# A change to a kernel

A Trainium2 kernel in Tile. Each change is traced through the code before it is run; then its result is given, and at the end why.

## The inputs

The reference program's inputs, by name, type and shape:

~~~text
x: float32 [64, 128, 128]
ctx_768: float32 [64, 77, 96]
L0_xattn_w_q: float32 [128, 1024]
L0_xattn_w_kv: float32 [96, 2048]
L0_xattn_w_out: float32 [1024, 128]
L0_xattn_b_out: float32 [128]
L0_ffn_router_w: float32 [8, 128]
L0_ffn_w1: float32 [8, 176, 128]
L0_ffn_w2: float32 [8, 128, 176]
L0_ffn_w3: float32 [8, 176, 128]
L0_ffn_sw1: float32 [176, 128]
L0_ffn_sw2: float32 [128, 176]
L0_ffn_sw3: float32 [176, 128]
~~~

## The kernel

This version passes the check below. Parts that the changes do not touch are left out, as marked.

~~~python
from contextlib import ExitStack
import concourse.bass as bass
import concourse.tile as tile
from concourse import mybir
from concourse._compat import with_exitstack
from concourse.masks import make_identity
F32 = mybir.dt.float32
BF16 = mybir.dt.bfloat16
I32 = mybir.dt.int32
AF = mybir.ActivationFunctionType
ALU = mybir.AluOpType
AX = mybir.AxisListType
B, NQ, D = 64, 128, 128
NKV, DC = 77, 96
KM, KS = 64, 16
KR = NKV - KM
KP = 2 * NKV
NH, HD = 16, 64
INNER = NH * HD
NT = 10
E, I = 8, 176
IR = I - 128
HI = 64 + IR
W1, W3, WR, W2F, W2R, WALL = 0, 128, 256, 256 + HI, 384 + HI, 512 + HI
G = 4
NG = B // G
SETS = (9, 5, 2)
LATE = 3
SUMS = 2
KEPT = 10
QUAD = 4
def n_blocks(n):
    return 2 * n * G * NQ // 128 + E - 1
def n_quads(n):
    return -(-n_blocks(n) // QUAD)
T = G * NQ
EPS = 1e-5
AHEAD = 2
NAT = 2
NHR = 2
NX1 = 3
DW = D + 2
NOWHERE = -1.0
LEAST = 2.0**-126
SCALE = HD ** -0.5
# ... lines 46 to 63 left out
):
    nc = tc.nc
    PSUM = bass.MemoryType.PSUM
    const = ctx.enter_context(tc.tile_pool(name="const", bufs=1))
    grp = ctx.enter_context(tc.tile_pool(name="grp", bufs=2))
    dram = ctx.enter_context(tc.tile_pool(name="dram", bufs=1, space=bass.MemoryType.DRAM))
    small = ctx.enter_context(tc.tile_pool(name="small", bufs=3))
    ps_s = ctx.enter_context(tc.tile_pool(name="ps_s", bufs=1, space=PSUM))
    ps_g = ctx.enter_context(tc.tile_pool(name="ps_g", bufs=6, space=PSUM))
    bat = ctx.enter_context(tc.tile_pool(name="bat", bufs=2))
    ffn = ctx.enter_context(tc.tile_pool(name="ffn", bufs=2))
    per_set = ctx.enter_context(tc.tile_pool(name="per_set", bufs=2))
    def weights_of(engine, w, q, n, name):
        to = ffn.tile([128, WALL], F32, tag="w", name=f"{name}_{q}", bufs=2 * QUAD)
        to = to[:, : 4 * n].rearrange("p (m d) -> p m d", d=n)
        engine.dma_start(out=to, in_=w[:, 4 * q : 4 * (q + 1), :])
        return to
# ... lines 81 to 84 left out
    mhalf = const.tile([128, G], F32, name="mhalf")
    nc.gpsimd.memset(mhalf, -0.5)
    nc.scalar.activation(small.tile([128, G], F32, tag="shift", name="first_exp"), mhalf, AF.Exp)
    def load_keys(g):
        cT = grp.tile([DC, G, NKV], F32, tag="cT", name=f"cT_{g}", bufs=2)
        nc.sync.dma_start(out=cT, in_=ctxT[:, g * G : (g + 1) * G, :])
        return cT
    def load_inputs(g):
        xg = grp.tile([128, G, D], F32, tag="xg", name=f"xg_{g}", bufs=2)
        nc.sync.dma_start(out=xg, in_=x[g])
        return xg
    def load_first_keys(g):
        cM = grp.tile([DC, G // 2, 3 * KM], F32, tag="cM", name=f"cM_{g}", bufs=2)
        nc.sync.dma_start(out=cM, in_=ctxM[:, g * G // 2 : (g + 1) * G // 2, :])
        return cM
    def load_transposed(g):
        xgT = grp.tile([D, T], F32, tag="xgT", name=f"xgT_{g}", bufs=2)
        nc.sync.dma_start(
            out=xgT.rearrange("d (b t) -> d b t", t=NQ), in_=xT[:, g * G : (g + 1) * G, :]
        )
        return xgT
    def load_last_keys(g):
        cR = grp.tile([DC, 2 * G * KS], F32, tag="cR", name=f"cR_{g}", bufs=1)
        nc.sync.dma_start(out=cR.rearrange("c (b k) -> c b k", k=KS), in_=ctxR[:, g * G : (g + 2) * G, :])
        return cR
# ... lines 110 to 116 left out
    bo_sb = const.tile([128, D], F32, name="bo_sb")
    rw_sb = const.tile([D, E], F32, name="rw_sb")
    wsh_sb = const.tile([128, WALL], F32, name="wsh_sb")
    wx_sb = const.tile([128, E, WALL], F32, name="wx_sb")
# ... lines 121 to 123 left out
    def load_expert(e):
        nc.sync.dma_start(out=wx_sb[:, e, :], in_=wx[e * 128 : (e + 1) * 128, :])
    def keys_room(name):
        return grp.tile([D, QUAD * WALL], F32, tag="kx", name=name)
    ident = const.tile([128, 128], F32, name="ident")
    make_identity(nc, ident)
    ats = []
    for i in range(NAT):
        a = const.tile([128, 8 * (KM + KS)], F32, name=f"at_{i}")
        nc.gpsimd.memset(a[:, 8 * (KM + KR) :], 0.0)
        ats.append(a)
    most = max(SETS)
    rows = most * T + 128
    nb = QUAD * n_quads(most)
    rank = const.tile([128, G, E], F32, name="rank")
    upto = const.tile([128, E, E], F32, name="upto")
    first_row = const.tile([128, E], F32, name="first_row")
    block_no = const.tile([128, nb], F32, name="block_no")
    block_row = const.tile([128, nb], F32, name="block_row")
    ones = const.tile([128, 128], BF16, name="ones")
    before = const.tile([128, 128], BF16, name="before")
    dest = const.tile([128, 2 * G], F32, name="dest")
    hrs = [const.tile([128, T], F32, name=f"hr_{i}") for i in range(NHR)]
    nobody = const.tile([128, DW], F32, name="nobody")
    def iota(to, pattern, base, step):
        nc.gpsimd.iota(to, pattern, base=base, channel_multiplier=step, allow_small_or_imprecise_dtypes=True)
    def more_constants():
        for e in range(E):
            nc.gpsimd.memset(rank[:, :, e : e + 1], float(E - e))
        nc.gpsimd.memset(upto, 0.0)
        for e in range(E):
            nc.gpsimd.memset(upto[:, e, : e + 1], 1.0)
            nc.gpsimd.memset(first_row[:, e : e + 1], float(e * rows))
        iota(block_no, [[1, nb]], 0, 0)
        iota(block_row, [[128, nb]], 0, 1)
        nc.gpsimd.memset(ones, 1.0)
        nc.gpsimd.affine_select(before, ones, [[1, 128]], ALU.is_gt, 0.0, base=0, channel_multiplier=-1)
        iota(dest, [[1, 2 * G]], nb * 128, 2 * G)
        for h in hrs:
            nc.gpsimd.memset(h, 0.0)
        nc.gpsimd.memset(nobody, 0.0)
        nc.gpsimd.memset(nobody[:, D : D + 1], NOWHERE)
        for to in sent:
            nc.sync.dma_start(out=to[E * rows :, :], in_=nobody)
    sent = [dram.tile([E * rows + 128, DW], F32, name=f"sent_{i}") for i in range(len(SETS))]
    answers = [dram.tile([most * 2 * T + nb * 128, D], F32, name=f"answers_{i}") for i in range(len(SETS))]
    last_values = [dram.tile([128, NH * D], F32, name=f"last_values_{i}") for i in range(NG // 2)]
    parked = [dram.tile([128, G, D], F32, name=f"parked_{g}") for g in range(NG)]
    wkq_sb = const.tile([DC, NH, D], F32, name="wkq_sb")
    wvo_sb = const.tile([DC, NH, D], F32, name="wvo_sb")
    def bank(name, p=128):
        return ps_g.tile([128, 512], F32, tag="g", name=name)[:p]
    def folded(q, left, right, name):
        pws = [bank(f"{name}_{q}_{odd}", DC) for odd in range(2)]
        for m in range(4):
            for odd in range(2):
                half = slice(HD * odd, HD * (odd + 1))
                nc.tensor.matmul(
                    pws[odd][:, m * D : (m + 1) * D],
                    left[q][half, m, :],
                    right[q][half, m, :],
                    start=True,
                    stop=True,
                )
        return [(slice(8 * q + odd, 8 * (q + 1), 2), pw.rearrange("p (h d) -> p h d", d=D)) for odd, pw in enumerate(pws)]
    def centre(q):
        w = wq[q]
        mean = small.tile([128, 4], F32, tag="wmean", name=f"wmean_{q}", bufs=2)
        nc.vector.tensor_reduce(mean, w, AX.X, ALU.add)
        nc.vector.tensor_scalar(mean, mean, 1.0 / D, None, ALU.mult)
        nc.vector.tensor_tensor(
            w, w, mean.rearrange("p (m o) -> p m o", o=1).broadcast_to([128, 4, D]), ALU.subtract
        )
    def fold_keys(q):
        for hs, pw in folded(q, wk, wq, "pwq"):
            if q == 0:
                nc.scalar.mul(wkq_sb[:, hs, :], pw, SCALE)
            else:
                nc.vector.tensor_scalar(wkq_sb[:, hs, :], pw, SCALE, None, ALU.mult)
    def warm(n):
        pi = bank("pi")
        for _ in range(n):
            nc.tensor.matmul(pi[:, :128], ident, ident, start=True, stop=True)
    def fold_values(q):
        for hs, pw in folded(q, wv, wo, "pwv"):
            nc.scalar.copy(wvo_sb[:, hs, :], pw)
    class Norm:
        def __init__(self, name, src):
            self.name, self.src = name, src
        def stats(self):
            st = small.tile([128, G, 6], F32, tag="st", name=f"st_{self.name}")
            self.mv = small.tile([128, G, 2], F32, tag="mv", name=f"mv_{self.name}")
            for b in range(G):
                nc.vector.bn_stats(st[:, b, :], self.src[:, b, :])
            for b in range(G):
                nc.vector.bn_aggr(self.mv[:, b, :], st[:, b, :])
            ve = small.tile([128, G], F32, tag="ve", name=f"ve_{self.name}")
            nc.vector.tensor_scalar(ve, self.mv[:, :, 1], EPS, None, ALU.add)
            self.rs = small.tile([128, G], F32, tag="rs", name=f"rs_{self.name}")
            nc.gpsimd.tensor_tensor(self.rs, ve, mhalf, ALU.pow)
        def scale(self, to):
            self.to = to
            shift = small.tile([128, G], F32, tag="shift", name=f"shift_{self.name}")
            nc.vector.scalar_tensor_tensor(shift, self.mv[:, :, 0], -1.0, self.rs, ALU.mult, ALU.mult)
            for b in range(G):
                nc.scalar.activation(
                    to[:, b, :],
                    self.src[:, b, :],
                    AF.Identity,
                    scale=self.rs[:, b : b + 1],
                    bias=shift[:, b : b + 1],
                )
        def transposed(self, tag):
            pt = bank(f"pxT_{self.name}")
            for b in range(G):
                nc.tensor.transpose(pt[:, b * 128 : (b + 1) * 128], self.to[:, b, :], ident)
            xT = grp.tile([D, T], F32, tag=tag, name=f"{tag}_{self.name}", bufs=LATE)
            nc.scalar.copy(xT, pt)
            return xT
    def over_keys(a, n=NKV):
        return a.rearrange("p r (j o) -> p r j o", o=1).broadcast_to([128, 2, 4, n])
    class Attention:
        def __init__(self, g):
            self.g = g
            self.xg, self.cT = inputs.pop(g), contexts.pop(g)
            self.xgT = transposed.pop(g)
            self.norm = Norm(f"a{g}", self.xg)
            self.kx, self.vo, self.aT, self.sc, self.at = {}, {}, {}, {}, {}
        def residual(self):
            self.x1 = grp.tile([128, G, D], F32, tag="x1", name=f"x1_{self.g}", bufs=NX1)
            nc.gpsimd.tensor_tensor(
                self.x1, self.xg, bo_sb.rearrange("p (o d) -> p o d", o=1).broadcast_to([128, G, D]), ALU.add
            )
# ... lines 257 to 270 left out
        def scores(self, b, t):
# ... lines 272 to 274 left out
            ps = ps_s.tile([128, 2, 512], F32, tag="s", name=f"ps_{n}")
# ... lines 276 to 285 left out
            mx = small.tile([128, 2, 4], F32, tag="mx", name=f"mx_{n}")
            nc.vector.tensor_reduce(mx, sc, AX.X, ALU.max)
            self.sc[b, t] = at = bat.tile([128, 2, 4, NKV], F32, tag="sc", name=f"sc_{n}")
            nc.vector.tensor_tensor(at, sc, over_keys(mx), ALU.subtract)
        def exps(self, b, t):
            at = self.sc[b, t]
            nc.scalar.activation(at, at, AF.Exp, scale=self.norm.rs[:, b : b + 1])
        def weights(self, b, t):
            n = f"{self.g}_{b}_{t}"
            at = self.sc.pop((b, t))
            sm = small.tile([128, 2, 4], F32, tag="sm", name=f"sm_{n}")
            nc.vector.tensor_reduce(sm, at, AX.X, ALU.add)
            ri = small.tile([128, 2, 4], F32, tag="ri", name=f"ri_{n}")
            nc.vector.reciprocal(ri, sm)
            self.at[b, t] = to = ats[(2 * (self.g * G + b) + t) % NAT]
            main = to[:, : 8 * KM].rearrange("p (j r k) -> p r j k", r=2, j=4)
            if b % 2:
                for r in range(2):
                    nc.gpsimd.tensor_tensor(main[:, 1 - r], at[:, r, :, :KM], over_keys(ri, KM)[:, r], ALU.mult)
            else:
                nc.gpsimd.tensor_tensor(main, at[:, :, :, :KM], over_keys(ri, KM), ALU.mult)
            rest = to[:, 8 * KM : 8 * NKV].rearrange("p (k r j) -> p r j k", r=2, j=4)
            nc.gpsimd.tensor_tensor(rest, at[:, :, :, KM:], over_keys(ri, KR), ALU.mult)
        def values(self, p, i):
            bs = (2 * p, 2 * p + 1)
            if i == 0:
                for b in bs:
                    self.vo[b] = bat.tile([128, NT, D], F32, tag="vo", name=f"vo_{self.g}_{b}", bufs=4)
# ... lines 314 to 326 left out
            for half, b in enumerate(bs[::-1] if r else bs):
                rows = slice(KM * half, KM * (half + 1))
                nc.scalar.copy(self.vo[b][rows, 4 * t : 4 * (t + 1), :], pv[rows].rearrange("p (m d) -> p m d", d=D))
        def transposes(self, b, t):
            n = f"{self.g}_{b}_{t}"
            if t == 0:
                self.aT[b] = bat.tile([128, NT, NQ], F32, tag="aT", name=f"aT_{self.g}_{b}")
            aT = self.aT[b]
            keys = self.at.pop((b, t))
            for i, m in enumerate((4, 1)):
                pa = bank(f"pa_{n}_{i}")
                for j in range(m):
                    c = 512 * i + 128 * j
                    nc.tensor.transpose(pa[:, j * NQ : (j + 1) * NQ], keys[:, c : c + 128], ident)
                first = 8 + t if i else 4 * t
                dst = aT[:, first : first + m, :].rearrange("p m q -> p (m q)")
                nc.scalar.copy(dst, pa[:, : m * NQ])
        def out(self, b):
            vo, aT = self.vo.pop(b), self.aT.pop(b)
            py = bank(f"py_{self.g}_{b}")
            for m in range(NT):
                nc.tensor.matmul(py[:, :D], aT[:, m, :], vo[:, m, :], start=(m == 0), stop=(m == NT - 1))
            nc.vector.tensor_tensor(self.x1[:, b, :], py[:, :D], self.x1[:, b, :], ALU.add)
    def comparisons(name):
        return small.tile([128, max(T, E * nb)], F32, tag="c", name=name, bufs=1)
    def values_of_last(g, i, to=None):
        pn = bank(f"pn_{g}_{i}")
        nc.tensor.matmul(
            pn,
            last_keys[g],
            wvo_sb.rearrange("c (t s) d -> c s t d", t=2)[:, 2 * i : 2 * (i + 1)],
            start=True,
            stop=True,
        )
        vn = to or comparisons(f"vn_{g}_{i}")[:, :T]
        nc.scalar.copy(vn, pn)
        nc.scalar.dma_start(out=last_values[g // 2][:, T * i : T * (i + 1)], in_=vn)
    def wide(a, shape):
        return a.rearrange("p (b o) -> p b o", o=1).broadcast_to(shape)
    def tops(a, shape):
        return a.rearrange("p (o e) -> p o e", o=1).broadcast_to(shape)
    class Set:
        def __init__(self, i, start):
            self.i, self.start, self.n = i, start, SETS[i]
            self.quads = n_quads(self.n)
            self.count = None
            self.scatters = []
            self.answered = []
    hr_no = [0]
    def gated(name, up, silu=False, n=T):
        p1 = bank(f"p1_{name}")
        up(p1, W1, 128)
        p3 = bank(f"p3_{name}")
        up(p3, W3, 128)
        a = ffn.tile([128, T], F32, tag="a", name=f"a_{name}")
        h = ffn.tile([128, T], F32, tag="h", name=f"h_{name}", bufs=3)
        of = slice(0, n)
        if silu:
            nc.scalar.activation(a[:, of], p1[:, of], AF.Silu)
            nc.vector.scalar_tensor_tensor(h[:, of], a[:, of], 2.0, p3[:, of], ALU.mult, ALU.mult)
        else:
            nc.scalar.activation(a[:, of], p1[:, of], AF.Tanh, scale=0.5)
            u = ffn.tile([128, T], F32, tag="u", name=f"u_{name}")
            nc.vector.scalar_tensor_tensor(u[:, of], a[:, of], 1.0, p1[:, of], ALU.add, ALU.mult)
            nc.vector.tensor_tensor(h[:, of], u[:, of], p3[:, of], ALU.mult)
        return h
    def gated_rest(name, up, silu=False, n=T):
        pr = bank(f"ph_{name}")
        up(pr, WR, HI)
        a = ffn.tile([128, T], F32, tag="a", name=f"ar_{name}")
        hr = hrs[hr_no[0] % NHR]
        hr_no[0] += 1
        of = slice(0, n)
        if silu:
            nc.scalar.activation(a[64:HI, of], pr[:IR, of], AF.Silu)
            nc.vector.scalar_tensor_tensor(hr[:IR, of], a[64:HI, of], 2.0, pr[64:HI, of], ALU.mult, ALU.mult)
        else:
            nc.scalar.activation(a[:IR, of], pr[:IR, of], AF.Tanh, scale=0.5)
            u = ffn.tile([128, T], F32, tag="u", name=f"ur_{name}")
            nc.vector.scalar_tensor_tensor(u[64:HI, of], a[:IR, of], 1.0, pr[:IR, of], ALU.add, ALU.mult)
            nc.vector.tensor_tensor(hr[:IR, of], u[64:HI, of], pr[64:HI, of], ALU.mult)
        return hr
    class Router:
        def __init__(self, g, st, x1):
            self.g, self.st, self.x1 = g, st, x1
            self.j = g - st.start
            self.norm = Norm(f"f{g}", x1)
        def t3(self, tag):
            return small.tile([128, G, E], F32, tag=tag, name=f"{tag}_{self.g}", bufs=1)
        def t2(self, tag):
            return small.tile([128, G], F32, tag=tag, name=f"{tag}_{self.g}", bufs=1)
        def stats(self):
            self.norm.stats()
        def normed(self):
            self.pay = grp.tile([128, 2, G, DW], F32, tag="pay", name=f"pay_{self.g}", bufs=1)
            self.norm.scale(self.pay[:, 0, :, :D])
        def transpose(self):
            self.x2T = self.norm.transposed("x2T")
            nc.scalar.copy(self.pay[:, 1, :, :D], self.pay[:, 0, :, :D])
        def logits(self):
            pl = bank(f"pl_{self.g}")
            for b in range(G):
                nc.tensor.matmul(
                    pl[:, b * E : (b + 1) * E], self.x2T[:, b * NQ : (b + 1) * NQ], rw_sb, start=True, stop=True
                )
            self.lg = lg = self.t3("lg")
            nc.vector.tensor_copy(lg.rearrange("p b e -> p (b e)"), pl[:, : G * E])
            m = self.t2("gm")
            nc.vector.tensor_reduce(m, lg, AX.X, ALU.max)
            self.sc = sc = self.t3("gsc")
            nc.vector.tensor_tensor(sc, lg, wide(m, sc.shape), ALU.subtract)
            nc.scalar.activation(sc, sc, AF.Exp)
        def first_max(self, src, k):
            mk = self.t2(f"gm{k}")
            nc.vector.tensor_reduce(mk, src, AX.X, ALU.max)
            eq = self.t3("geq")
            nc.vector.tensor_tensor(eq, src, wide(mk, src.shape), ALU.is_equal)
            nc.vector.tensor_tensor(eq, eq, rank, ALU.mult)
            ik = self.t2(f"gi{k}")
            nc.vector.tensor_reduce(ik, eq, AX.X, ALU.max)
            nc.vector.tensor_tensor(self.oh[:, k], eq, wide(ik, src.shape), ALU.is_equal)
        def choose(self):
            sc = self.sc
            s = self.t2("gs")
            nc.vector.tensor_reduce(s, sc, AX.X, ALU.add)
            ri = self.t2("gri")
            nc.vector.reciprocal(ri, s)
            nc.vector.tensor_tensor(sc, sc, wide(ri, sc.shape), ALU.mult)
            nc.vector.scalar_tensor_tensor(sc, sc, LEAST, sc, ALU.is_ge, ALU.mult)
            self.oh = small.tile([128, 2, G, E], F32, tag="oh", name=f"oh_{self.g}", bufs=1)
            self.first_max(sc, 0)
        def choose_second(self):
            rest = self.t3("grest")
            nc.vector.scalar_tensor_tensor(rest, self.oh[:, 0], -2.0, self.sc, ALU.mult, ALU.add)
            self.first_max(rest, 1)
            self.sel = small.tile([128, G, E], BF16, tag="sel", name=f"sel_{self.g}", bufs=2)
            nc.vector.tensor_tensor(self.sel, self.oh[:, 0], self.oh[:, 1], ALU.add)
        def place(self):
# ... lines 465 to 483 left out
            pos = small.tile([128, 2 * G], F32, tag="pos", name=f"pos_{g}", bufs=1)
            for src, to, by in ((at, pos, 1.0), (self.lg, self.pay[:, :, :, D + 1].rearrange("p c b -> p c b"), 0.5)):
                m = small.tile([128, 2, G, E], F32, tag="picked", name=f"picked_{g}", bufs=2)
# ... lines 487 to 492 left out
            self.row = small.tile([128, 2 * G], I32, tag="row", name=f"row_{g}", bufs=2)
            nc.vector.tensor_copy(self.row, pos)
            nc.vector.tensor_scalar(
                self.pay[:, :, :, D], dest.rearrange("p (c b) -> p c b", c=2), float(2 * T * j), None, ALU.add
            )
            count = small.tile([128, E], BF16, tag="count", name=f"count_{g}", bufs=2)
            part = small.tile([128, E], F32, tag="part", name=f"part_{g}", bufs=1)
            nc.vector.tensor_reduce(part, sel.rearrange("p b e -> p e b"), AX.X, ALU.add)
            if j:
                nc.vector.tensor_tensor(count, part, st.count, ALU.add)
            else:
                nc.vector.tensor_copy(count, part)
            st.count = count
        def send(self, c, b):
            st = self.st
            i = c * G + b
            ins = nc.gpsimd.indirect_dma_start(
                out=sent[st.i],
                out_offset=bass.IndirectOffsetOnAxis(ap=self.row[:, i : i + 1], axis=0),
                in_=self.pay[:, c, b, :],
                in_offset=None,
            )
            for other in st.scatters:
                tc.declare_no_dep(ins.ins, other.ins, reason="rows of their own")
            st.scatters.append(ins)
        def up(self, to, c, m):
            nc.tensor.matmul(to[:m], wsh_sb[:, c : c + m], self.x2T, start=True, stop=True)
        def shared_up(self, silu=False):
            self.h = gated(f"s{self.g}", self.up, silu)
        def shared_rest(self, silu=False):
            self.hr = gated_rest(f"s{self.g}", self.up, silu)
        def shared_down(self):
            py = bank(f"pf_{self.g}")
            for b in range(G):
                ts = slice(b * NQ, (b + 1) * NQ)
                nc.tensor.matmul(py[:, ts], self.h[:, ts], wsh_sb[:, W2F:W2R], start=True, stop=False)
                nc.tensor.matmul(py[:, ts], self.hr[:, ts], wsh_sb[:, W2R:], start=False, stop=True)
            x1f = self.x1.rearrange("p b d -> p (b d)")
            nc.vector.scalar_tensor_tensor(x1f, py, 0.5, x1f, ALU.mult, ALU.add)
        def park(self):
            nc.sync.dma_start(out=parked[self.g], in_=self.x1)
    def values(a, most, engine=mybir.EngineType.SP):
        return nc.values_load_multi_w_load_instructions(
            a,
            engines=[engine],
            min_val=0,
            max_val=most,
            skip_runtime_bounds_check_because="counts and tables lie in this range whatever the inputs",
        )[1]
    def tables(st):
        n = st.i
        nq = QUAD * st.quads
        pc = bank(f"pc_{n}")[:, :E]
        nc.tensor.matmul(pc, ones, st.count, start=True, stop=True)
        def t(tag, *shape):
            return small.tile([128, *shape], F32, tag=tag, name=f"{tag}_{n}", bufs=1)
        cnt = t("cnt", E)
        nc.vector.tensor_copy(cnt, pc)
        end = small.tile([128, E], I32, tag="end", name=f"end_{n}", bufs=1)
        nc.vector.tensor_tensor(end, cnt, first_row, ALU.add)
        ends = values(end[0:1, : E // 2], E * rows - 128) + values(end[0:1, E // 2 :], E * rows - 128)
        for r0 in ends:
            ins = nc.sync.dma_start(out=sent[n][bass.ds(r0, 128), :], in_=nobody)
            for other in st.scatters:
                tc.declare_no_dep(ins.ins, other.ins, reason="rows of their own")
            st.scatters.append(ins)
        nj = st.n * G
        def c(n, m):
            to = comparisons(f"c_{st.i}_{n}_{m}")
            return to[:, : n * m].rearrange("p (n m) -> p n m", m=m)
        c1 = c(E, nj)
        nc.vector.tensor_tensor(c1, wide(cnt, c1.shape), tops(block_row[:, :nj], c1.shape), ALU.is_gt)
        blocks = t("blocks", E)
        nc.vector.tensor_reduce(blocks, c1, AX.X, ALU.add)
        c2 = c(E, E)
        nc.vector.tensor_tensor(c2, upto, tops(blocks, c2.shape), ALU.mult)
        last = t("last", E)
        nc.vector.tensor_reduce(last, c2, AX.X, ALU.add)
        c3 = c(nq, E)
        nc.vector.tensor_tensor(c3, wide(block_no[:, :nq], c3.shape), tops(last, c3.shape), ALU.is_ge)
        ex = t("ex", nq)
        nc.vector.tensor_reduce(ex, c3, AX.X, ALU.add)
        nc.vector.tensor_tensor(c3, c3, tops(blocks, c3.shape), ALU.mult)
        done = t("done", nq)
        nc.vector.tensor_reduce(done, c3, AX.X, ALU.add)
        r = t("r", nq)
        nc.vector.scalar_tensor_tensor(r, done, -128.0, block_row[:, :nq], ALU.mult, ALU.add)
        nc.vector.scalar_tensor_tensor(r, ex, float(rows), r, ALU.mult, ALU.add)
        st.from_row = per_set.tile([128, nq], I32, tag="from_row", name=f"from_row_{n}")
        nc.vector.tensor_scalar(st.from_row, r, float(E * rows), None, ALU.min)
        st.w_row = per_set.tile([128, nq], I32, tag="w_row", name=f"w_row_{n}")
        nc.vector.tensor_scalar(st.w_row, ex, float(E - 1), None, ALU.min)
    class Quad:
        def __init__(self, st, q):
            self.st, self.q, self.name = st, q, f"{st.i}_{q}"
            self.n = min(QUAD, n_blocks(st.n) - QUAD * q)
        def load(self):
            st = self.st
            self.xb = ffn.tile([128, QUAD, DW], F32, tag="xb", name=f"xb_{self.name}", bufs=4)
            froms = values(st.from_row[0:1, QUAD * self.q : QUAD * self.q + self.n], E * rows)
            for j in range(self.n):
                ins = nc.sync.dma_start(out=self.xb[:, j, :], in_=sent[st.i][bass.ds(froms[j], 128), :])
                for other in st.scatters:
                    tc.add_manual_dep(
                        ins.ins,
                        other.ins.name,
                        mybir.DependencyInfo(mybir.DependencyClass.Sync, mybir.DependencyReason.DATA),
                        reason="rows of this block",
                    )
        def weights(self, room=None):
            self.w = []
            half = QUAD // 2
            for k, (engine, copy) in enumerate(
                ((mybir.EngineType.Activation, nc.scalar.copy), (mybir.EngineType.DVE, nc.vector.tensor_copy))
            ):
                first = QUAD * self.q + half * k
                n = min(half, self.n - half * k)
                for j, e in enumerate(values(self.st.w_row[0:1, first : first + n], E - 1, engine)):
                    if room is None:
                        w = ffn.tile([128, WALL], F32, tag="w", name=f"w_{self.name}_{half * k + j}", bufs=2 * QUAD)
                    else:
                        w = room[:, (half * k + j) * WALL : (half * k + j + 1) * WALL]
                    copy(w, wx_sb[:, bass.ds(e, 1), :].rearrange("p o w -> p (o w)"))
                    self.w.append(w)
        def transpose(self):
            pt = bank(f"pt_{self.name}")
            for j in range(self.n):
                nc.tensor.transpose(pt[:, j * 128 : (j + 1) * 128], self.xb[:, j, :D], ident)
            self.xT = ffn.tile([D, T], F32, tag="xT", name=f"xT_{self.name}")
            nc.scalar.copy(self.xT[:, : self.n * 128], pt[:, : self.n * 128])
        def up(self, to, c, m):
            for j in range(self.n):
                ts = slice(j * 128, (j + 1) * 128)
                nc.tensor.matmul(to[:m, ts], self.w[j][:, c : c + m], self.xT[:, ts], start=True, stop=True)
        def first(self, silu=False):
            self.h = gated(self.name, self.up, silu, self.n * 128)
        def rest(self, silu=False):
            self.hr = gated_rest(self.name, self.up, silu, self.n * 128)
        def down(self, room=None):
            py = bank(f"pq_{self.name}")
            for j in range(self.n):
                ts = slice(j * 128, (j + 1) * 128)
                nc.tensor.matmul(py[:, ts], self.h[:, ts], self.w[j][:, W2F:W2R], start=True, stop=False)
                nc.tensor.matmul(py[:, ts], self.hr[:, ts], self.w[j][:, W2R:], start=False, stop=True)
            self.to = small.tile([128, QUAD], I32, tag="to", name=f"to_{self.name}")
            first, n = QUAD * self.q, self.n
            nc.vector.tensor_tensor(self.to[:, :n], self.xb[:, :n, D], block_row[:, first : first + n], ALU.max)
            self.y = ffn.tile([128, QUAD, D], F32, tag="y", name=f"y_{self.name}") if room is None else room
            for j in range(n):
                nc.scalar.mul(self.y[:, j, :], py[:, j * 128 : (j + 1) * 128], self.xb[:, j, D + 1 : D + 2])
        def answer(self, j):
            st = self.st
            ins = nc.gpsimd.indirect_dma_start(
                out=answers[st.i],
                out_offset=bass.IndirectOffsetOnAxis(ap=self.to[:, j : j + 1], axis=0),
                in_=self.y[:, j, :],
                in_offset=None,
            )
            for other in st.answered:
                tc.declare_no_dep(ins.ins, other.ins, reason="rows of their own")
            st.answered.append(ins)
    class Combine:
        def __init__(self, st, j, queue=nc.sync, routers=None):
            self.st, self.j, self.queue, self.routers = st, j, queue, routers
            self.g = st.start + j
        def load(self, ended=False):
            st, j = self.st, self.j
            if ended:
                room = bat.tile([128, NT, D], F32, tag="vo", name=f"ya_{st.i}_{j}", bufs=4)
                self.answers = room[:, : 2 * G].rearrange("p (c b) d -> p c b d", c=2)
            else:
                self.answers = ffn.tile([128, 2, G, D], F32, tag="ya", name=f"ya_{st.i}_{j}", bufs=3)
            if self.routers is None:
                if ended and j % 2:
                    self.x1 = grp.tile([128, G, D], F32, tag="xg", name=f"yx_{st.i}_{j}", bufs=2)
                else:
                    self.x1 = ffn.tile([128, G, D], F32, tag="yx", name=f"yx_{st.i}_{j}", bufs=2)
                self.queue.dma_start(out=self.x1, in_=parked[self.g])
            else:
                self.x1 = self.routers[self.g].x1
            self.queue.dma_start(
# ... lines 674 to 677 left out
            )
        def add(self):
            for c in range(2):
                nc.vector.tensor_tensor(self.x1, self.x1, self.answers[:, c], ALU.add)
        def store(self):
            g = self.g
            self.queue.dma_start(out=out[g], in_=self.x1)
    units = [(g, b, t) for g in range(NG) for b in range(G) for t in range(2)]
    plan = {}
    def at(when, *steps):
        plan.setdefault(when, []).extend(steps)
# ... lines 689 to 691 left out
    def attention_of(g):
        if g not in atts:
            atts[g] = Attention(g)
        return atts[g]
    def stats(g):
        attention_of(g).norm.stats()
    def residual(g):
        attention_of(g).residual()
    def pairs(step, n, k):
        pair, i = divmod(k, n)
        g, p = divmod(pair, G // 2)
        if g < NG:
            getattr(attention_of(g), step)(p, i)
    def keys(k):
        pairs("keys", 8, k)
    def values_of_first(k):
        pairs("values", 4, k)
    def load_group(g):
        contexts[g] = load_keys(g)
        inputs[g] = load_inputs(g)
    def load_first_keys_of(g):
        first_keys[g] = load_first_keys(g)
    def load_last_keys_of(g):
        last_keys[g] = load_last_keys(g)
    def load_transposed_group(g):
        transposed[g] = load_transposed(g)
    for g in range(NG):
        p = 16 * g
        for k in range(p, p + 16):
            at(k, lambda k=k: keys(k + 12))
        if g + 1 < NG:
            if g + 2 < NG:
                at(p + 5, lambda g=g: load_group(g + 2))
                at(p + 12, lambda g=g: load_transposed_group(g + 2))
            at(p + 2, lambda g=g: stats(g + 1))
            at(p + 3, lambda g=g: load_first_keys_of(g + 1))
            at(p + 12, lambda g=g: residual(g + 1))
            if g % 2:
                at(p - 8, lambda g=g: load_last_keys_of(g + 1))
                for i in range(4):
                    at(p + 2 + 2 * i, lambda g=g, i=i: values_of_last(g + 1, i))
    def route(g, step, *args):
        if g not in routers:
            routers[g] = Router(g, next(s for s in sets if s.start <= g < s.start + s.n), atts[g].x1)
        getattr(routers[g], step)(*args)
    def routing(g, p, *steps):
        for k, step in steps:
            at(p + k, lambda step=step: route(g, step))
    g = 0
    for i, n in enumerate(SETS):
        sets.append(Set(i, g))
        g += n
    assert g == NG
    for g in range(NG - 1):
        p = 16 * (g + 1)
        routing(g, p, (0, "stats"), (1, "normed"), (3, "transpose"), (4, "logits"), (5, "choose"), (6, "choose_second"))
    for st in sets:
        for g in range(st.start, min(st.start + st.n, NG - 1)):
            p = 16 * (g + 1)
            routing(g, p, (8, "place"))
            if g < NG - LATE:
                routing(g, p, (11, "shared_up"), (12, "shared_rest"), (14, "shared_down"), (17, "park"))
            for k in range(4):
                for c in range(2):
                    at(p + 9 + k, lambda g=g, c=c, b=k: routers[g].send(c, b))
    end = 16 * NG
    for st in sets[:-1]:
        p = 16 * (st.start + st.n)
        at(p + 10, lambda st=st: tables(st))
        st.ready = p + 16
    for g in range(2, 2 + E):
        at(16 * g + 8, lambda e=g - 2: load_expert(e))
    kept = []
    for st, after in zip(sets, sets[1:]):
        quads = [Quad(st, q) for q in range(st.quads)]
        until = after.ready - 8 if after is not sets[-1] else end - 4
        if after is sets[-1]:
            quads, kept = quads[:-KEPT], quads[-KEPT:]
        for q, quad in enumerate(quads):
            p = st.ready + (until - st.ready) * q // (len(quads) - 1)
            at(p - 3, quad.load)
            at(p - 1, quad.weights)
            at(p, quad.transpose)
            at(p + 1, quad.first)
            at(p + 2, quad.rest)
            at(p + 4, quad.down)
            for j in range(quad.n):
                at(p + 5 + j // 2, lambda quad=quad, j=j: quad.answer(j))
        if after is not sets[-1]:
            for j in range(SUMS):
                c = Combine(st, j)
                at(p + 7 + 7 * j, c.load)
                at(p + 10 + 7 * j, c.add)
                at(p + 11 + 7 * j, c.store)
    before_last, last_set = sets[-2:]
    steps = ("load", "weights", "transpose", "first", "rest", "down", "answer")
    def job_of(quad, n):
        job = {k: getattr(quad, k) for k in steps}
        if n % 4 > 1:
            job["weights"] = lambda: quad.weights(keys_room(f"w_{quad.name}"))
        if n > 2:
            job["first"] = lambda: quad.first(silu=True)
            job["rest"] = lambda: quad.rest(silu=True)
        if n % 2:
            job["down"] = lambda: quad.down(bat.tile([128, NT, NQ], F32, tag="aT", name=f"y_{quad.name}")[:, :QUAD, :])
        job["answer"] = lambda: [quad.answer(j) for j in range(quad.n)]
        return job
    def last(step, *args):
        return lambda: route(NG - 1, step, *args)
    blocks = [job_of(quad, n) for n, quad in enumerate(kept + [Quad(last_set, q) for q in range(last_set.quads)])]
    def shared(g):
        job = {
            "first": lambda: route(g, "shared_up", True),
            "rest": lambda: route(g, "shared_rest", True),
            "down": lambda: route(g, "shared_down"),
        }
        if g < last_set.start:
            job["answer"] = lambda: route(g, "park")
        return job
    late = [shared(g) for g in range(NG - LATE, NG)]
    jobs = blocks[:KEPT] + late[:-2] + blocks[KEPT:] + late[-2:]
    passes = len(jobs)
    ahead_of = {
        1: [last("normed")],
        2: [last("transpose")],
        3: [last("choose")],
        4: [last("place")],
        5: [last("send", c, b) for b in range(G) for c in range(2)],
        7: [lambda: tables(last_set)],
    }
    within = {2: [last("logits")], 3: [last("choose_second")]}
    def ahead(k, step):
        ahead_of.setdefault(k, []).append(step)
    for k, job in enumerate(jobs):
        if k and "weights" in job:
            ahead(max(k - 2, 0), job["weights"])
    sums = [(j, Combine(sets[0], j)) for j in range(SUMS, sets[0].n)]
    sums += [(KEPT + LATE + j, Combine(before_last, j)) for j in range(before_last.n)]
    loads_of = {}
    for k, c in sums:
        loads_of[k] = lambda c=c: c.load(ended=True)
    for k, c in sums:
        ahead(k + 2, c.add)
        ahead(k + 2, c.store)
    for j, queue in zip(range(last_set.n), (nc.sync, nc.scalar)):
        c = Combine(last_set, j, queue, routers)
        ahead(passes, c.load)
        ahead(passes + 1, c.add)
        ahead(passes + 1, c.store)
    def ending():
        def do(k, step):
            if 0 <= k < passes:
                jobs[k].get(step, lambda: None)()
        for k in range(max(ahead_of) + 1):
            loads_of.get(k, lambda: None)()
            do(k + 2, "load")
            for step in ahead_of.get(k, ()):
                step()
            do(k, "first")
            do(k + 1, "transpose")
            for step in within.get(k, ()):
                step()
            do(k - 1, "down")
            do(k - 1, "answer")
# ... lines 856 to 859 left out
    at(end - 1, jobs[0]["transpose"])
    at(end, last("stats"))
    at(end + 3, ending)
    def run(when):
        for step in plan.pop(when, ()):
            step()
    def unit(k):
        g, b, t = units[k]
        return attention_of(g), b, t
    def start_unit(k, *between):
        a, b, t = unit(k)
        a.scores(b, t)
        for step in between:
            step()
        a.exps(b, t)
        a.weights(b, t)
# ... lines 876 to 883 left out
    fold_keys(1)
    start_unit(0, lambda: [keys(k) for k in range(4, 8)])
    start_unit(1, lambda: fold_values(0), lambda: fold_values(1), lambda: residual(0))
    for k in range(8, 12):
        keys(k)
    load_group(1)
    load_transposed_group(1)
    for i, tag in enumerate(("a", "a", "u", "u")):
        values_of_last(0, i, ffn.tile([128, T], F32, tag=tag, name=f"vn_0_{i}"))
    for k in range(2):
        values_of_first(k)
    for k in range(len(units) + 1):
        ahead = unit(k + AHEAD) if k + AHEAD < len(units) else None
        if ahead:
            ahead[0].scores(*ahead[1:])
        if k and k % 2 == 0:
            a, b, t = unit(k - 1)
            a.out(b)
        if k == len(units):
            break
        run(2 * k)
        a, b, t = unit(k)
        a.transposes(b, t)
        if ahead:
            ahead[0].exps(*ahead[1:])
        values_of_first(k + 2)
        run(2 * k + 1)
        if ahead:
            ahead[0].weights(*ahead[1:])
    while plan:
        run(min(plan))
    last = {}
    for ins in list(nc.cur_bb.bb.instructions):
        before_it = last.get(ins.engine)
        if before_it is not None:
            tc.add_manual_dep(
                ins,
                before_it.name,
                mybir.DependencyInfo(mybir.DependencyClass.NoSync, mybir.DependencyReason.DATA),
                reason="program order",
            )
        last[ins.engine] = ins
def _laid_out(inputs):
    import numpy as np
    a = {k: np.asarray(v) for k, v in inputs.items()}
    f = np.float32
    def packed(w1, w3, w2):
        w = np.zeros((128, WALL), f)
        w[:, W1:W3] = w1[:128].T
        w[:, W3:WR] = w3[:128].T
        w[:, WR : WR + IR] = w1[128:].T
        w[:, WR + 64 : W2F] = w3[128:].T
        w[:, W2F:W2R] = w2[:, :128].T
        w[:IR, W2R:] = w2[:, 128:].T
        return w
    keys = a["ctx_768"].transpose(2, 0, 1)
# ... lines 940 to 943 left out
    def by_pair(w):
        return w.reshape(NH // 2, 128, -1).transpose(1, 0, 2)
# ... lines 946 to 961 left out
def kernel(**inputs):
# ... lines 963 to 968 left out
    for name, v in _laid_out(inputs).items():
        v = _np.ascontiguousarray(v)
        arrays[f"in_{name}_dram"] = v
        args.append(nc.dram_tensor(f"in_{name}_dram", v.shape, mybir.dt.from_np(v.dtype), kind="ExternalInput").ap())
    out = nc.dram_tensor("out_0_dram", (NG, NQ, G, D), F32, kind="ExternalOutput").ap()
# ... lines 974 to 979 left out
~~~

## The check

Each version is built for the chip and then run in the instruction-level simulator with its race detector on. The run must end, and the outputs must be finite and agree with the reference within bounds. A version can fail by a data race, a semaphore race, a deadlock, NaN or inf, wrong values, a read of memory that it has not written, or a refusal by the build. The simulator fills memory that was never written with NaN and refuses most reads of bytes that still belong to an earlier tile. Tile gives a tile its slot at its first write; tiles of one tag take their slots in the order in which the code first writes them, while other ready work may be reordered; a deadlock over slots is found when the kernel is built. The race detector takes semaphore waits and drains, with what follows from them, as order. Queue order serves between TensorE's matmuls and transposes, except in the row-tile case below; on another engine it does not order a compute instruction's write after an earlier compute instruction's read, whatever the distance. It also counts as data races, when nothing orders them, two engines on one PSUM bank and 32-partition quadrant, reads included; two matmuls from different row tiles of one tiling mode into one bank and quadrant; and two Pool instructions in which different Q7 cores both read or both write the same 16 partitions, the cores being counted from each operand's start partition. A wait on an engine's compute instruction covers its earlier compute instructions. Most reads of SBUF or PSUM bytes last written under another tensor's name are refused, padding included.

## Change 1, to the kernel above

~~~diff
--- before.py
+++ after.py
@@ -162,7 +162,7 @@
         for h in hrs:
             nc.gpsimd.memset(h, 0.0)
         nc.gpsimd.memset(nobody, 0.0)
-        nc.gpsimd.memset(nobody[:, D : D + 1], NOWHERE)
+        iota(nobody[:, D : D + 1], [[1, 1]], 0, 1)
         for to in sent:
             nc.sync.dma_start(out=to[E * rows :, :], in_=nobody)
     sent = [dram.tile([E * rows + 128, DW], F32, name=f"sent_{i}") for i in range(len(SETS))]
@@ -373,6 +373,16 @@
             self.scatters = []
             self.answered = []
     hr_no = [0]
+    put_off = []
+    within_attention = [True]
+    def soon(step):
+        if within_attention[0]:
+            put_off.append(step)
+        else:
+            step()
+    def put_off_now():
+        while put_off:
+            put_off.pop(0)()
     def gated(name, up, silu=False, n=T):
         p1 = bank(f"p1_{name}")
         up(p1, W1, 128)
@@ -386,9 +396,11 @@
             nc.vector.scalar_tensor_tensor(h[:, of], a[:, of], 2.0, p3[:, of], ALU.mult, ALU.mult)
         else:
             nc.scalar.activation(a[:, of], p1[:, of], AF.Tanh, scale=0.5)
-            u = ffn.tile([128, T], F32, tag="u", name=f"u_{name}")
-            nc.vector.scalar_tensor_tensor(u[:, of], a[:, of], 1.0, p1[:, of], ALU.add, ALU.mult)
-            nc.vector.tensor_tensor(h[:, of], u[:, of], p3[:, of], ALU.mult)
+            def gate():
+                u = ffn.tile([128, T], F32, tag="u", name=f"u_{name}")
+                nc.vector.scalar_tensor_tensor(u[:, of], a[:, of], 1.0, p1[:, of], ALU.add, ALU.mult)
+                nc.vector.tensor_tensor(h[:, of], u[:, of], p3[:, of], ALU.mult)
+            soon(gate)
         return h
     def gated_rest(name, up, silu=False, n=T):
         pr = bank(f"ph_{name}")
@@ -402,9 +414,11 @@
             nc.vector.scalar_tensor_tensor(hr[:IR, of], a[64:HI, of], 2.0, pr[64:HI, of], ALU.mult, ALU.mult)
         else:
             nc.scalar.activation(a[:IR, of], pr[:IR, of], AF.Tanh, scale=0.5)
-            u = ffn.tile([128, T], F32, tag="u", name=f"ur_{name}")
-            nc.vector.scalar_tensor_tensor(u[64:HI, of], a[:IR, of], 1.0, pr[:IR, of], ALU.add, ALU.mult)
-            nc.vector.tensor_tensor(hr[:IR, of], u[64:HI, of], pr[64:HI, of], ALU.mult)
+            def gate():
+                u = ffn.tile([128, T], F32, tag="u", name=f"ur_{name}")
+                nc.vector.scalar_tensor_tensor(u[64:HI, of], a[:IR, of], 1.0, pr[:IR, of], ALU.add, ALU.mult)
+                nc.vector.tensor_tensor(hr[:IR, of], u[64:HI, of], pr[64:HI, of], ALU.mult)
+            soon(gate)
         return hr
     class Router:
         def __init__(self, g, st, x1):
@@ -539,14 +553,16 @@
             max_val=most,
             skip_runtime_bounds_check_because="counts and tables lie in this range whatever the inputs",
         )[1]
+    def comparison(st, n, m):
+        to = comparisons(f"c_{st.i}_{n}_{m}")
+        return to[:, : n * m].rearrange("p (n m) -> p n m", m=m)
+    def table(st, tag, *shape):
+        return small.tile([128, *shape], F32, tag=tag, name=f"{tag}_{st.i}", bufs=1)
     def tables(st):
         n = st.i
-        nq = QUAD * st.quads
         pc = bank(f"pc_{n}")[:, :E]
         nc.tensor.matmul(pc, ones, st.count, start=True, stop=True)
-        def t(tag, *shape):
-            return small.tile([128, *shape], F32, tag=tag, name=f"{tag}_{n}", bufs=1)
-        cnt = t("cnt", E)
+        cnt = table(st, "cnt", E)
         nc.vector.tensor_copy(cnt, pc)
         end = small.tile([128, E], I32, tag="end", name=f"end_{n}", bufs=1)
         nc.vector.tensor_tensor(end, cnt, first_row, ALU.add)
@@ -557,25 +573,24 @@
                 tc.declare_no_dep(ins.ins, other.ins, reason="rows of their own")
             st.scatters.append(ins)
         nj = st.n * G
-        def c(n, m):
-            to = comparisons(f"c_{st.i}_{n}_{m}")
-            return to[:, : n * m].rearrange("p (n m) -> p n m", m=m)
-        c1 = c(E, nj)
+        c1 = comparison(st, E, nj)
         nc.vector.tensor_tensor(c1, wide(cnt, c1.shape), tops(block_row[:, :nj], c1.shape), ALU.is_gt)
-        blocks = t("blocks", E)
+        st.blocks = blocks = table(st, "blocks", E)
         nc.vector.tensor_reduce(blocks, c1, AX.X, ALU.add)
-        c2 = c(E, E)
+        c2 = comparison(st, E, E)
         nc.vector.tensor_tensor(c2, upto, tops(blocks, c2.shape), ALU.mult)
-        last = t("last", E)
-        nc.vector.tensor_reduce(last, c2, AX.X, ALU.add)
-        c3 = c(nq, E)
+        st.last = table(st, "last", E)
+        nc.vector.tensor_reduce(st.last, c2, AX.X, ALU.add)
+    def tables_of_blocks(st):
+        n, nq, blocks, last = st.i, QUAD * st.quads, st.blocks, st.last
+        c3 = comparison(st, nq, E)
         nc.vector.tensor_tensor(c3, wide(block_no[:, :nq], c3.shape), tops(last, c3.shape), ALU.is_ge)
-        ex = t("ex", nq)
+        ex = table(st, "ex", nq)
         nc.vector.tensor_reduce(ex, c3, AX.X, ALU.add)
         nc.vector.tensor_tensor(c3, c3, tops(blocks, c3.shape), ALU.mult)
-        done = t("done", nq)
+        done = table(st, "done", nq)
         nc.vector.tensor_reduce(done, c3, AX.X, ALU.add)
-        r = t("r", nq)
+        r = table(st, "r", nq)
         nc.vector.scalar_tensor_tensor(r, done, -128.0, block_row[:, :nq], ALU.mult, ALU.add)
         nc.vector.scalar_tensor_tensor(r, ex, float(rows), r, ALU.mult, ALU.add)
         st.from_row = per_set.tile([128, nq], I32, tag="from_row", name=f"from_row_{n}")
@@ -635,8 +650,8 @@
                 nc.tensor.matmul(py[:, ts], self.h[:, ts], self.w[j][:, W2F:W2R], start=True, stop=False)
                 nc.tensor.matmul(py[:, ts], self.hr[:, ts], self.w[j][:, W2R:], start=False, stop=True)
             self.to = small.tile([128, QUAD], I32, tag="to", name=f"to_{self.name}")
-            first, n = QUAD * self.q, self.n
-            nc.vector.tensor_tensor(self.to[:, :n], self.xb[:, :n, D], block_row[:, first : first + n], ALU.max)
+            n = self.n
+            nc.scalar.copy(self.to[:, :n], self.xb[:, :n, D])
             self.y = ffn.tile([128, QUAD, D], F32, tag="y", name=f"y_{self.name}") if room is None else room
             for j in range(n):
                 nc.scalar.mul(self.y[:, j, :], py[:, j * 128 : (j + 1) * 128], self.xb[:, j, D + 1 : D + 2])
@@ -758,6 +773,7 @@
     for st in sets[:-1]:
         p = 16 * (st.start + st.n)
         at(p + 10, lambda st=st: tables(st))
+        at(p + 11, lambda st=st: tables_of_blocks(st))
         st.ready = p + 16
     for g in range(2, 2 + E):
         at(16 * g + 8, lambda e=g - 2: load_expert(e))
@@ -815,11 +831,11 @@
         1: [last("normed")],
         2: [last("transpose")],
         3: [last("choose")],
-        4: [last("place")],
         5: [last("send", c, b) for b in range(G) for c in range(2)],
         7: [lambda: tables(last_set)],
+        8: [lambda: tables_of_blocks(last_set)],
     }
-    within = {2: [last("logits")], 3: [last("choose_second")]}
+    within = {2: [last("logits")], 3: [last("choose_second")], 4: [last("place")]}
     def ahead(k, step):
         ahead_of.setdefault(k, []).append(step)
     for k, job in enumerate(jobs):
@@ -901,15 +917,19 @@
             a.out(b)
         if k == len(units):
             break
+        put_off_now()
         run(2 * k)
         a, b, t = unit(k)
         a.transposes(b, t)
         if ahead:
             ahead[0].exps(*ahead[1:])
         values_of_first(k + 2)
+        put_off_now()
         run(2 * k + 1)
         if ahead:
             ahead[0].weights(*ahead[1:])
+    put_off_now()
+    within_attention[0] = False
     while plan:
         run(min(plan))
     last = {}
~~~

### Trace

1. The diff, hunk by hunk.
 - `nobody[:, D]`: `memset(..., NOWHERE)` becomes `iota(nobody[:, D : D + 1], [[1, 1]], 0, 1)`, which gives partition p the value p.
 - `put_off`, `soon`, `put_off_now`: a list of steps delayed during attention.
 - `gated` and `gated_rest`: the non-silu VectorE pair moves into `gate`. Tags a, u, h, the two `hrs` tiles and tag-g PSUM banks are touched.
 - `tables` is split into `tables` and `tables_of_blocks`, with `st.blocks` and `st.last` carried between them.
 - `Quad.down`: `self.to` becomes a ScalarE copy of `xb[:, :n, D]`; the max with `block_row` goes.
 - `tables_of_blocks` is planned at p + 11, and at 8 in the ending. `place` moves from `ahead_of[4]` to `within[4]`.
 - `put_off_now()` is called before each `run` of the main loop and after the loop.

2. Is the iota legal, and written before use? It writes a [128, 1] fp32 SBUF column from GpSimd, after `memset(nobody, 0.0)` on the same tile. Each Q7 core writes its own 16 partitions in both, and Tile orders the pair. The DMAs into `sent[E * rows :]` follow in the code. The operand itself is sound.

3. Does delaying the gates overfill tag a (2 buffers)? Set 0 has n_blocks(9) = 2·9·512/128 + 7 = 79 blocks and 20 quads, ready at 16·9 + 16 = 160, until 240 − 8 = 232. So p = 160 + 72q//19: 160, 163, 167, 171, 174, ..., 232, with spacing of at least 3. `first` runs at p + 1 and `rest` at p + 2, so one `when` holds at most one gated step of a quad and one of a shared part. Two a tiles fit, and their gates come before the next `run`. Set 1 has 2 early quads, at 240 and 252. This closes.

4. Can a delayed gate hold a bank that something ahead of it on VectorE needs? After an odd `run` come `weights`, `scores` and, at an even unit, `out`, whose VectorE add precedes the gate. `shared_up` at 16m + 11 is followed by such an `out`. At 171 the later tag-g tiles are the `down` of q = 2 (167 + 4), the `transpose` of q = 3 at 171, then `py`: with p1 and p3 that makes 5. At 187, `first` of q = 7 (p = 186) adds 2: p1, p3, 2, `py` = 5. At 203, `rest` of q = 11 (p = 201) adds 1, giving 4. Each is within 6, so `py` does not wait for the gate's p1. After an even `run` come `transposes`, `exps` and `values_of_first`, whose printed lines put nothing on VectorE before the gate. Parts of `scores` and `values` are left out; the printed lines show no cycle.

5. Are h and hr written before their reads? Shared: up at 11, rest at 12, down at 14; the gates run before the next `run`, hence before 14. Quads: p + 1, p + 2, down at p + 4. A second use of one `hrs` tile before its `down` would need two more rests within two steps, which the spacing of 3 excludes. The last early quad, p = 252, has first at 253, rest at 254 and down at 256; its gates come before `within_attention[0] = False`. The ending then emits gates at once. Closed.

6. The split tables. Set 0: `tables` at 154, `tables_of_blocks` at 155, first `load` at 157. Set 1: 234, 235, 237. Last set: 7, then 8. Its first block is job KEPT + 2 = 12, loaded at k = 10 with its weights also at 10. `blocks` and `last` are tiles with one buffer and their own tags, first written in `tables` and read before the next set's. No read precedes a write.

7. `place` at `within[4]` precedes `send` in `ahead_of[5]` and follows `choose_second` at `within[3]`; `tables(last_set)` at 7 finds `st.count`. Part of `place` is left out, but its position does not break this order.

8. Is `nc.scalar.copy(self.to[:, :n], self.xb[:, :n, D])` legal and right for true rows? SBUF to SBUF, fp32 to int32. A sent row carries `dest` ≥ nb·128 plus 2·T·j, larger than every `block_row`, so the dropped max changed nothing there. True rows keep their answers.

9. What about padding rows? Before, −1 was lifted by the max to `block_row`, which is 128·block + p: a different row for every block. Now a padding row at position i after an expert's end carries the value i, whatever the block. An unused block has `from_row` clamped by `ALU.min` to E·rows and reads the whole of `nobody`: values 0 to 127. A partly filled block with r true rows carries 0 to 127 − r at partitions r to 127. Within one DMA the values are distinct. Between blocks every padded block includes row 0 of `answers[st.i]`.

10. How many padded blocks are there? Take the last set: 2·2·512 = 2048 pairs, 16 full blocks' worth, n_blocks(2) = 23. If m experts end in a partial block, the padding totals less than 128·m and is a multiple of 128, say 128·t with t ≤ m − 1 (t = 0 when m = 0). Used blocks are 16 + t, unused 7 − t, padded m + 7 − t ≥ 8 for m > 0. With m = 0 it is 7. These lie in n_quads(2) = 6 quads, so some quad holds two padded blocks whatever the counts. For set 0, 7 unused blocks or at least 8 padded ones exist as well.

11. Does anything order the two scatters of one quad? `answer(j)` issues `nc.gpsimd.indirect_dma_start(out=answers[st.i], ...)`, and the loop over `st.answered` runs `tc.declare_no_dep(..., reason="rows of their own")`, removing the write-after-write edge. Both read `self.to` and `self.y`, produced before either, so no wait comes between them through a buffer. The y slot's reuse orders only later quads. The queue gives no help: the Trainium skill's page on DMA says two DMAs through the same engine are not ordered, and only a wait on the first's completion semaphore orders them. Two writes to row 0 of `answers` are thus in flight unordered.

12. Does this spoil values? Rows below nb·128 are spare; true answers lie at nb·128 and above. The lines of `Combine.load` that read are left out, but `dest` starts there. The outputs would stay right; the fault is the overlap itself, which falsifies the declared reason.

13. Weighing. Delayed gates, split tables and the moved `place` close on the counts above. The certain fault is that `iota` on `nobody[:, D]` together with the loss of the max sends padding of different blocks to the same DRAM rows through scatters declared independent, on every input. A race detector that follows scattered rows should report a write-write race on `answers`. What remains uncertain is how finely it follows indirect destinations. The forecast is a data race.

Verdict before the run: it fails with a data race (chance of passing: 25 in 100).

### Result

The version failed with a data race.

~~~text
RaceCondition: Single-core race (core 0)
WRITE(answers_0_141) without proper synchronization with prior op WRITE(answers_0_141) that updates DMASW6_49 to 368, but this WRITE only waited on DMASW6_49 >= 352. Both are SDMA packets (numbered per (queue, engine) ring, over the whole run, in the order their producers registered them): prior is packet #182 on SWDGE queue 0 (qPoolDynamic) engine 0; current is packet #183 on SWDGE queue 0 (qPoolDynamic) engine 0: same ring (engine 0), but no packet from #182 up to (not including) #183 carries DMB or WB, and a bit on the later packet itself orders nothing before it. Remedy: DMB or WB on the e [cut]
Prior Instruction I-9861 :  PL DMACopy wait:S[DMASW6_49]>=352 out=[dt.float32@answers_0_141_set:[[128, 19456], [1, 128]]] in=[dt.float32@y_0_18_9739_set+256:[[512, 128], [1, 128]], dt.int32@to_0_18_9737_set+2:[[4, 128], [1, 1]], R[Pool_last_index_9859]] queue=qPoolDynamic mode=Copy oob_is_err=True cce_op=AluOpType.bypass single_packet=False ant_dge_precooked=False  update:S[DMASW6_49]+=16
Current Instruction I-9864 :  PL DMACopy wait:S[DMASW7_49]>=352 out=[dt.float32@answers_0_141_set:[[128, 19456], [1, 128]]] in=[dt.float32@y_0_18_9739_set+384:[[512, 128], [1, 128]], dt.int32@to_0_18_9737_set+3:[[4, 128], [1, 1]], R[Pool_last_index_9862]] queue=qPoolDynamic mode=Copy oob_is_err=True cce_op=AluOpType.bypass single_packet=False ant_dge_precooked=False  update:S[DMASW7_49]+=16
  F
~~~

## Trying a fix

Steps 9 to 11 found it: I-9861 and I-9864 scatter columns 2 and 3 of `to_0_18`, blocks 74 and 75, into answers_0_141, both naming row 0. The current write's wait on DMASW7_49 leaves DMASW6_49 at 352, not 368. The ScalarE copy that dropped the max is the fault.

~~~diff
--- before.py
+++ after.py
@@ -651,6 +651,6 @@
                 nc.tensor.matmul(py[:, ts], self.hr[:, ts], self.w[j][:, W2R:], start=False, stop=True)
             self.to = small.tile([128, QUAD], I32, tag="to", name=f"to_{self.name}")
-            n = self.n
-            nc.scalar.copy(self.to[:, :n], self.xb[:, :n, D])
+            first, n = QUAD * self.q, self.n
+            nc.vector.tensor_tensor(self.to[:, :n], self.xb[:, :n, D], block_row[:, first : first + n], ALU.max)
             self.y = ffn.tile([128, QUAD, D], F32, tag="y", name=f"y_{self.name}") if room is None else room
             for j in range(n):
~~~

Padding at partition p carries p - r, or p in an unused block, never above `block_row` = 128·block + p. The max therefore gives every block its own spare rows, even with the `iota` kept, and true destinations start at nb·128. The restored VectorE step needs only `xb` and a `to` slot, so it waits for no delayed gate. The left-out lines of `place` and a fault hidden later in the ending remain the risk; a pass is likely. Chance of passing: 88 in 100.

The patched version passed the check.

The pass (the patched version was not run on a chip) confirms that giving each block its own spare rows cures the fault. The message names no row: "both naming row 0" follows from the code, if both blocks hold padding. "waits for no delayed gate" is false: earlier gates stand ahead of it in VectorE's program order. The ScalarE copy is given up. The `iota` stays, but under the max its values no longer choose the rows.

## Why change 1 failed

The rule that decides is the one in the Trainium skill's DMA page: two writes of different DMAs are ordered by a wait on the first one's completion semaphore, not by their ring. With no such wait between the scatters, `declare_no_dep` is sound here only while the rows differ; before the change, `ALU.max` with `block_row` kept them so.

On a chip (not run) the clash likely harms nothing: true answers lie above the spare rows, though the reading lines of `Combine.load` are left out.

The trace in hindsight. The forecast of a data race was right; steps 9 to 11 decided it. Two steps hold a wrong number. Step 3: "160, 163, 167, 171, 174" should end in 175, since 72·4//19 = 15; the spacing of at least 3 stands. Step 6: "job KEPT + 2 = 12, loaded at k = 10" should be job KEPT + 1 = 11, loaded at k = 9, as `late[:-2]` holds one job; `tables_of_blocks` at 8 still precedes it. Steps 4, 7 and 12 leaned on left-out lines. The result settles the doubt about indirect destinations: the detector reports this clash. The patched version keeps the delayed gates, the split tables, the moved `place` and the `iota`.

To carry over. When a change alters what padding rows carry as a scatter destination, recompute the rows for two padded blocks and test them against every `declare_no_dep` that calls those rows disjoint.
